# A change to a kernel

A Trainium2 kernel in raw Bass. Each change is traced through the code before it is run; then its result is given, and at the end why.

## The inputs

From the reference program:

~~~python
kernel_name = 'mk_pixart_seq_d4_seqx_r8_1edab1'
~~~

The reference program's inputs, by name, type and shape:

~~~text
x: float32 [16, 128, 128]
cond_1024: float32 [16, 128]
ctx_1024: float32 [16, 77, 128]
mask_BxS2_bf1: bool [16, 77]
mask_SxS_bk0: bool [128, 128]
L0_xcond_adaLN_W: float32 [128, 1152]
L0_xcond_adaLN_b: float32 [1152]
L0_xcond_norm1_w: float32 [128]
L0_xcond_qkv_W: float32 [128, 384]
L0_xcond_attn_out_W: float32 [128, 128]
L0_xcond_normc_w: float32 [128]
L0_xcond_cq_W: float32 [128, 128]
L0_xcond_ck_W: float32 [128, 128]
L0_xcond_cv_W: float32 [128, 128]
L0_xcond_co_W: float32 [128, 128]
L0_xcond_norm2_w: float32 [128]
L0_xcond_mlp_W1: float32 [128, 512]
L0_xcond_mlp_b1: float32 [512]
L0_xcond_mlp_W2: float32 [512, 128]
L0_xcond_mlp_b2: float32 [128]
L1_xcond_Wq: float32 [128, 128]
L1_xcond_bq: float32 [128]
L1_xcond_Wkv: float32 [128, 256]
L1_xcond_bkv: float32 [256]
L1_xcond_Wp: float32 [128, 128]
L1_xcond_bp: float32 [128]
L1_xcond_Wss_q: float32 [128, 256]
L1_xcond_bss_q: float32 [256]
L1_xcond_Wss_kv: float32 [128, 256]
L1_xcond_bss_kv: float32 [256]
L2_xcond_ada_w: float32 [128, 768]
L2_xcond_ada_b: float32 [768]
L2_xcond_qkv_w: float32 [128, 384]
L2_xcond_qkv_b: float32 [384]
L2_xcond_self_o_w: float32 [128, 128]
L2_xcond_self_o_b: float32 [128]
L2_xcond_norm2_g: float32 [128]
L2_xcond_norm2_b: float32 [128]
L2_xcond_q_w: float32 [128, 128]
L2_xcond_q_b: float32 [128]
L2_xcond_kv_w: float32 [128, 256]
L2_xcond_kv_b: float32 [256]
L2_xcond_cross_o_w: float32 [128, 128]
L2_xcond_cross_o_b: float32 [128]
L2_xcond_mlp_w1: float32 [128, 512]
L2_xcond_mlp_b1: float32 [512]
L2_xcond_mlp_w2: float32 [512, 128]
L2_xcond_mlp_b2: float32 [128]
L3_xcond_ln_gamma: float32 [128]
L3_xcond_ln_beta: float32 [128]
L3_xcond_Wq: float32 [128, 128]
L3_xcond_Wk: float32 [128, 128]
L3_xcond_Wv: float32 [128, 128]
L3_xcond_router_W: float32 [384, 3]
L3_xcond_router_b: float32 [3]
L3_xcond_e_w1: float32 [3, 384, 256]
L3_xcond_e_b1: float32 [3, 256]
L3_xcond_e_w2: float32 [3, 256, 128]
L3_xcond_e_b2: float32 [3, 128]
L3_xcond_gate_w1: float32 [384, 128]
L3_xcond_gate_b1: float32 [128]
L3_xcond_gate_w2: float32 [128, 128]
L3_xcond_gate_b2: float32 [128]
L3_xcond_out_w: float32 [128, 128]
L3_xcond_out_b: float32 [128]
~~~

## The kernel

This version passes the check below. Parts that the changes do not touch are left out, as marked.

~~~python
from contextlib import ExitStack
import numpy as np
import concourse.bass as bass
from concourse import mybir
F32 = mybir.dt.float32
BF16 = mybir.dt.bfloat16
U8 = mybir.dt.uint8
ACT = mybir.ActivationFunctionType
ALU = mybir.AluOpType
AX = mybir.AxisListType.X
B, T, D, C = 16, 128, 128, 77
H, HD = 16, 8
GB = 4
NS = 2
ITERS = B // (GB * NS)
N = GB * T
# ... lines 17 to 50 stand in the diff
       dict(kw=C, q="wq1", k="wkv1", v=None, bq="bq1", bk="bk1", o="wp1", row=R_P1, gate=None),
       dict(kw=T, q="qkv2", k=1, v=2, bq="qb2", bk="kb2", o="so2", row=R_S2, gate=3),
       dict(kw=C, q="q2", k="kv2", v=None, bq="cq2", bk="ck2", o="co2", row=R_C2, gate=None)]
KBLK = [W_AT["qkv0"] + 1, W_AT["ck0"], W_AT["wkv1"], W_AT["qkv2"] + 1, W_AT["kv2"]]
VBLK = [W_AT["qkv0"] + 2, W_AT["cv0"], W_AT["wkv1"] + 1, W_AT["qkv2"] + 2, W_AT["kv2"] + 1]
def norm_parts(k):
    return [(f"l{k}", "stat"), (f"l{k}", "apply"), (f"l{k}", "t")]
X3_PARTS = ["q", "k", "v", "s", "pt", "ev", "lg", "lt"] + [f"h{c}" for c in range(7)] + ["e0", "e1", "e2", "rt", "g", "y"]
BETWEEN = [
# ... lines 60 to 68 left out
JOBS = NAT * NS * GB
def merge(k, s_att, between, s_bet, first, last):
    out, done = [], 0
    for i in range(4 * GB):
        out.append(("A", (k * NS + s_att) * GB + i // 4, i % 4))
        upto = len(between) * (i - first + 1) // (last - first + 1) if first <= i <= last else (
            len(between) if i > last else 0)
        while done < upto:
# ... lines 77 to 87 stand in the diff
        for _job in ([_u[1] + "a", _u[1] + "b"] if _u in (("p0", "q"), ("p0", "k")) else [_u[1]]):
            LIN_AT[(_u[0], _s, _job)] = _n
            _n += 1
LIN_JOBS = _n
assert LIN_JOBS % 2 == 0
# ... lines 93 to 97 left out
GATED = ["o0", "o1", "m0", "o3", "m1", "x3"]
GATED_ORDER = [(u[0], s) for kind, u, s in UNITS if kind == "B" and u[1] == "y" and u[0] in GATED]
def norm_turn(it, k, s):
    return it * len(LN_ORDER) + LN_ORDER.index((k, s)) + 1
def gated_turn(it, st, s):
    return it * len(GATED_ORDER) + GATED_ORDER.index((st, s)) + 1
def job_turn(it, j, part=0, per=1):
    return it * (JOBS * per) + j * per + part + 1
def job_of(j):
# ... lines 107 to 113 stand in the diff
        def sb(name, shape, dt=F32):
            return ctx.enter_context(nc.sbuf_tensor(name, shape, dt))
        def ps(name, shape, dt=F32):
            return ctx.enter_context(nc.psum_tensor(name, shape, dt))
        def sem(name):
            return ctx.enter_context(nc.semaphore(name))
        lin = ps("lin", [128, 2, 512])
        sco = ps("sco", [128, 2, 512])
        sct = ps("sct", [128, 2, 512])
        avp = ps("avp", [128, 512])
        mtp = ps("mtp", [128, 1024], BF16)
        W = sb("W", [128, NW, 128])
        Wrot = sb("Wrot", [128, 2, 128])
        col = sb("col", [128, NCOL])
        rw = sb("rw", [128, 3, 3])
        rb = sb("rb", [3, 1])
        condT = sb("condT", [128, B])
        scondT = sb("scondT", [128, B])
        modv = sb("modv", [128, 21, B])
        tab = sb("tab", [128, NT, B])
        cosT = sb("cosT", [128, T])
        sinT = sb("sinT", [128, T])
        ident = sb("ident", [128, 128])
        identb = sb("identb", [128, 128], BF16)
        rowb = sb("rowb", [128, NR, 128], BF16)
        oneb = sb("oneb", [128, 512], BF16)
        ind48 = sb("ind48", [128, H])
        indb = sb("indb", [128, H, 128], BF16)
        onesp = sb("onesp", [128, 4, 32])
        mqk8 = sb("mqk8", [128, T], U8)
        mkq8 = sb("mkq8", [128, T], U8)
        mc8 = sb("mc8", [1, B * C], U8)
        mqk = sb("mqk", [128, T], BF16)
# ... lines 147 to 155 stand in the diff
            gbc.append(sb(f"gbc{s}", [128, GB, NG * 128]))
            tabg.append(sb(f"tabg{s}", [128, NT, GB]))
            mcg.append(sb(f"mcg{s}", [128, GB, C], BF16))
            mv.append(sb(f"mv{s}", [128, GB, 2]))
            bst.append(sb(f"bst{s}", [128, GB, 6]))
            rstd.append(sb(f"rstd{s}", [128, 2, GB]))
            xn.append(sb(f"xn{s}", [128, GB, D]))
            hT.append(sb(f"hT{s}", [128, N]))
            qT.append(sb(f"qT{s}", [128, N]))
            qb.append(sb(f"qb{s}", [128, N], BF16))
            kT.append(sb(f"kT{s}", [128, N]))
            Vp.append(sb(f"Vp{s}", [128, GB, H, 32]))
# ... lines 168 to 192 stand in the diff
        silu_done = sem("silu_done")
# ... lines 194 to 200 stand in the diff
        lin_free = [sem(f"lin_free{i}") for i in range(2)]
        ln_bn, ln_stats, ln_eps, ln_rstd, ln_xn = (sem(n) for n in ("ln_bn", "ln_stats", "ln_eps", "ln_rstd", "ln_xn"))
        rope_parts, rope_q, rope_k, qb_ready = (sem(n) for n in ("rope_parts", "rope_q", "rope_k", "qb_ready"))
        kbd_ready, kbb_ready = sem("kbd_ready"), sem("kbb_ready")
        s_full, s_free, m_ready, mhi_ready, m_split, mt_full, mt_ready = (sem(n) for n in (
            "s_full", "s_free", "m_ready", "mhi_ready", "m_split", "mt_full", "mt_ready"))
        st_full, st_free, av_full, rden_ready, av_free = (sem(n) for n in (
            "st_full", "st_free", "av_full", "rden_ready", "av_free"))
# ... lines 209 to 215 stand in the diff
            return W[:, a, :] if n == 1 else W[:, a:a + n, :]
        def c_(name, k=0):
            a = C_AT[name] + k
            return col[:, a:a + 1]
        def hold(eng):
            eng.nop(nofuse=True)
        def lin_ready(eng, it, st, s, job):
            eng.wait_ge(lin_full[lin_bank(st, s, job)], lin_turn(it, st, s, job))
        def lin_taken(eng, it, st, s, job):
            eng.wait_ge(lin_free[lin_bank(st, s, job)], lin_turn(it, st, s, job) + 1)
            hold(eng)
        def lin_ap(st, s, job, p=128):
            return lin[0:p, lin_bank(st, s, job), :]
        def diag(s, kw):
            v = Vp[s][0:kw]
            return bass.AP(tensor=v.tensor, offset=v.offset, ap=[list(v.ap[0]), [128, 16], [40, 4], [1, 8]])
        def res_ready(eng, it, st, s):
            before = {"l0": None, "l1": "o0", "l2": "o1", "l3": "m0", "l5": "o2", "l6": "o3", "l7": "o4", "l8": "m1"}[st]
            if before in GATED:
                eng.wait_ge(x_ready, gated_turn(it, before, s))
            elif before:
                lin_taken(eng, it, before, s, "y")
# ... lines 238 to 263 stand in the diff
                    base = it * (NS * GB) + s * GB
# ... lines 265 to 277 stand in the diff
                t = C if k == 4 else 128
                eps = 1e-6 if k in (5, 6, 7) else 1e-5
                pool.wait_ge(ln_stats, norm_turn(it, k, s))
                hold(pool)
                nc.gpsimd.tensor_scalar(rstd[s][0:t, 0, :], mv[s][0:t, :, 1], eps, None, ALU.add).then_inc(ln_eps, 1)
# ... lines 283 to 285 left out
            def keys(it, j, half):
# ... lines 287 to 296 left out
                nc.gpsimd.tensor_tensor(kbd[:, j % 3, h0:h0 + 8, 0:kw], k.broadcast_to([128, 8, kw]),
                                        hm[:, h0:h0 + 8].broadcast_to([128, 8, kw]), ALU.mult).then_inc(kbd_ready, 1)
            with pool.Fori(0, ITERS) as it:
                for kind, u, s in UNITS:
# ... lines 301 to 304 left out
                    elif kind == "A" and s in (0, 2) and u + 2 < JOBS:
                        keys(it, u + 2, s // 2)
                    elif kind == "B" and u[1] == "stat":
# ... lines 308 to 315 stand in the diff
                nc.scalar.activation(dst, src, ACT.Identity, **kw).then_inc(lin_free[lin_bank(st, s, job)], 1)
            def norm(it, k, s):
                st, t = f"l{k}", (C if k == 4 else 128)
                lin_ready(act, it, st, s, "t")
                src = lin_ap(st, s, "t")
                dst = hid[s][:, 5, :] if k == 4 else hT[s][:]
                for b in range(GB):
                    i = nc.scalar.activation(dst[:, b * t:(b + 1) * t], src[:, b * t:(b + 1) * t], ACT.Identity,
                                             bias=tabg[s][:, 2 * k + 1, b:b + 1], scale=tabg[s][:, 2 * k, b:b + 1])
                i.then_inc(lin_free[lin_bank(st, s, "t")], 1)
            def project(it, a, s, part):
                A, st = ATT[a], f"p{a}"
                if a > 0 and part != "v":
                    dst, n, bias = (qT, N, A["bq"]) if part == "q" else (kT, GB * A["kw"], A["bk"])
# ... lines 330 to 342 left out
            def mlp(it, k, s, c):
                st = f"m{k}"
                lin_ready(act, it, st, s, f"h{c}")
                nc.scalar.activation(hid[s][:, c, :], lin_ap(st, s, f"h{c}"), ACT.Gelu_apprx_tanh,
                                     bias=c_("m10" if k == 0 else "m12", c)).then_inc(
                                         lin_free[lin_bank(st, s, f"h{c}")], 1)
            def mixture(it, s, part):
# ... lines 350 to 352 left out
                elif part == "s":
# ... lines 354 to 358 left out
                    i.then_inc(lin_free[lin_bank(st, s, "s")], 1)
# ... lines 360 to 366 left out
                elif part[0] == "h":
                    c = int(part[1:])
                    lin_ready(act, it, st, s, part)
                    for b in range(GB):
                        i = nc.scalar.activation(hid[s][:, c, b * T:(b + 1) * T],
                                                 lin_ap(st, s, part)[:, b * T:(b + 1) * T],
                                                 ACT.Silu, bias=tabg[s][:, T_ANCHOR + c, b:b + 1])
                    i.then_inc(lin_free[lin_bank(st, s, part)], 1)
                elif part == "rt":
                    copy_out(it, st, s, "rt", oT[s][:], lin_ap(st, s, "rt"))
                elif part == "g":
                    lin_ready(act, it, st, s, "g")
                    nc.scalar.activation(hid[s][:, 5, :], lin_ap(st, s, "g"), ACT.Sigmoid).then_inc(
                        lin_free[lin_bank(st, s, "g")], 1)
            with act.Fori(0, ITERS) as it:
                for kind, u, s in UNITS:
                    if kind == "START":
                        for j, half in ((0, 0), (0, 1), (1, 0)):
                            narrow(it, j, half)
                    elif kind == "A":
                        if s == 0 and u + 1 < JOBS:
                            narrow(it, u + 1, 1)
                        exps(it, u, s)
                        if s == 3 and u + 2 < JOBS:
                            narrow(it, u + 2, 0)
                    elif kind == "B":
                        st, part = u
                        k = int(st[1:])
                        if u == ("l0", "t"):
# ... lines 396 to 405 left out
        def _(dve):
            v = nc.vector
            n_setup = [0]
            def chain(i):
                n_setup[0] += 1
                i.then_inc(setup_dve, 1)
                dve.wait_ge(setup_dve, n_setup[0])
            v.memset(rowb[:], 0.0).then_inc(lin_free[0], 1)
            for s in range(NS):
                v.memset(mcg[s][:], 0.0)
            v.memset(rden[:], 0.0).then_inc(lin_free[1], 1)
            v.memset(oneb[:], 1.0).then_inc(s_free, 2)
# ... lines 418 to 436 stand in the diff
                    for r, nm in enumerate(("g2", "b2") if k == 6 else ("gam", "bet")):
                        v.tensor_copy(tab[:, 2 * k + r, :], c_(nm).broadcast_to([128, B]))
                    continue
                shift, scale, wcol = site
                w = c_(wcol) if wcol else 1.0
                v.tensor_scalar(tab[:, 2 * k, :], modv[:, scale, :], 1.0, w, ALU.add, ALU.mult)
# ... lines 443 to 469 stand in the diff
                if k != 4:
                    res_ready(dve, it, f"l{k}", s)
                for b in range(GB):
                    i = v.bn_stats(bst[s][0:t, b, :], src[0:t, b, :])
                i.then_inc(ln_bn, 1)
                dve.wait_ge(ln_bn, norm_turn(it, k, s))
                hold(dve)
                for b in range(GB):
                    i = v.bn_aggr(mv[s][0:t, b, :], bst[s][0:t, b, :])
# ... lines 479 to 485 stand in the diff
                    i = v.tensor_scalar((ctxs if k == 4 else xn)[s][0:t, b, :], src[0:t, b, :], mv[s][0:t, b, 0:1],
                                        rstd[s][0:t, 1, b:b + 1], ALU.subtract, ALU.mult)
                i.then_inc(ln_xn, 1)
            def values(it, a, s):
                st, kw = f"p{a}", ATT[a]["kw"]
                lin_ready(dve, it, st, s, "v")
                v.tensor_copy(diag(s, kw), lin_ap(st, s, "v", kw).rearrange(
                    "p (c h d) -> p c h d", h=4, d=8)).then_inc(lin_free[lin_bank(st, s, "v")], 1)
            def project(it, a, s, part):
# ... lines 495 to 498 left out
                if a == 0:
                    r, dst, done = (0, qT, rope_q) if part == "q" else (1, kT, rope_k)
                    for u, (job, tbl) in enumerate(((part + "a", cosT), (part + "b", sinT))):
                        lin_ready(dve, it, st, s, job)
                        v.tensor_tensor(t1[s][:, 2 * r + u, :].rearrange("p (b t) -> p b t", b=GB),
                                        lin_ap(st, s, job).rearrange("p (b t) -> p b t", b=GB),
                                        tbl[:].unsqueeze(1).broadcast_to([128, GB, T]), ALU.mult).then_inc(
# ... lines 506 to 508 left out
                    v.tensor_tensor(dst[s][:], t1[s][:, 2 * r, :], t1[s][:, 2 * r + 1, :], ALU.add).then_inc(done, 1)
# ... lines 510 to 521 left out
            def split(it, j):
# ... lines 523 to 525 left out
                v.tensor_tensor(mhl[:, 32:48], mx[:], mhl[:, 0:16], ALU.subtract).then_inc(m_split, 1)
# ... lines 527 to 529 left out
            def normalise(it, j):
                _, s, b = job_of(j)
                n = job_turn(it, j)
                dve.wait_ge(av_full, n)
                v.reciprocal(rden[:], avp[:, T:2 * T]).then_inc(rden_ready, 1)
                dve.wait_ge(rden_ready, n)
                v.tensor_tensor(oT[s][:, b * T:(b + 1) * T], avp[:, 0:T], rden[:], ALU.mult).then_inc(av_free, 1)
            def add_result(it, st, s, gate):
                lin_ready(dve, it, st, s, "y")
                y = lin_ap(st, s, "y").rearrange("p (b d) -> p b d", b=GB)
                free = lin_free[lin_bank(st, s, "y")]
                if gate is None:
                    v.tensor_tensor(xs[s][:], xs[s][:], y, ALU.add).then_inc(free, 1)
# ... lines 543 to 550 stand in the diff
                if part == "q":
                    lin_ready(dve, it, st, s, "q")
                    v.tensor_copy(qT[s][:], lin_ap(st, s, "q")).then_inc(lin_free[lin_bank(st, s, "q")], 1)
                elif part == "v":
                    lin_ready(dve, it, st, s, "v")
                    v.tensor_copy(hid[s][0:C, 6, :], lin_ap(st, s, "v", C)).then_inc(lin_free[lin_bank(st, s, "v")], 1)
                elif part == "s":
                    lin_ready(dve, it, st, s, "s")
# ... lines 559 to 561 left out
                    v.tensor_scalar(mx3[s][:, 1, :], mx3[s][:, 0, :], -float(D) ** -0.5, None,
                                    ALU.mult).then_inc(x3_neg, 1)
                elif part == "pt":
                    lin_taken(dve, it, st, s, "s")
                    v.tensor_reduce(mx3[s][:, 2, :], xn[s][:, :, 0:C], AX, ALU.add).then_inc(x3_sum, 1)
# ... lines 567 to 569 left out
                    v.tensor_tensor(xn[s][:, :, 0:C], xn[s][:, :, 0:C],
                                    mx3[s][:, 3, :].unsqueeze(2).broadcast_to([128, GB, C]), ALU.mult).then_inc(x3_p, 1)
                    lin_ready(dve, it, st, s, "pt")
                    v.tensor_copy(oT[s][0:C, :], lin_ap(st, s, "pt", C)).then_inc(lin_free[lin_bank(st, s, "pt")], 1)
                elif part == "lt":
# ... lines 575 to 578 left out
                    v.tensor_tensor(pr3[s][:, 0], lt, mx3[s][:, 0, :].unsqueeze(2).broadcast_to([128, GB, 3]),
                                    ALU.subtract).then_inc(lin_free[lin_bank(st, s, "lt")], 1)
                elif part == "h2":
                    dve.wait_ge(r3_exp, one)
                    v.tensor_reduce(mx3[s][:, 1, :], pr3[s][:, 1], AX, ALU.add).then_inc(r3_sum, 1)
                    dve.wait_ge(r3_sum, one)
                    v.reciprocal(mx3[s][:, 2, :], mx3[s][:, 1, :]).then_inc(r3_rec, 1)
                    dve.wait_ge(r3_rec, one)
                    v.tensor_tensor(pr3[s][:, 2], pr3[s][:, 1], mx3[s][:, 2, :].unsqueeze(2).broadcast_to([128, GB, 3]),
# ... lines 588 to 598 stand in the diff
                        if e == 0:
                            i = v.tensor_scalar(xn[s][:, b, :], src[:, b * D:(b + 1) * D], p, None, ALU.mult)
                        else:
                            i = v.scalar_tensor_tensor(out=xn[s][:, b, :], in0=src[:, b * D:(b + 1) * D], scalar=p,
                                                       in1=xn[s][:, b, :], op0=ALU.mult, op1=ALU.add)
                    i.then_inc(lin_free[lin_bank(st, s, part)], 1)
                elif part == "y":
                    lin_taken(dve, it, st, s, "g")
                    add_result(it, st, s, hid[s][:, 5, :].rearrange("p (b d) -> p b d", b=GB))
            with dve.Fori(0, ITERS) as it:
                for kind, u, s in UNITS:
# ... lines 610 to 625 left out
                    elif kind == "B":
# ... lines 627 to 634 left out
                        elif st[0] in "om" and part == "y":
                            if st == "o0":
                                dve.wait_ge(g_in_s[s], it * 16 + 16)
                            g = gate_of.get(st)
                            add_result(it, st, s, None if g is None else gbc[s][:, :, g * 128:(g + 1) * 128])
                        elif st == "x3":
                            mixture(it, s, part)
# ... lines 642 to 662 stand in the diff
                i.then_inc(lin_full[lin_bank(st, s, job)], 1)
            def linear(it, st, s, job, parts, n, m=128):
                take(it, st, s, job)
                for c, (w, a) in enumerate(parts):
                    i = mm(lin_ap(st, s, job, m)[:, 0:n], w, a, start=(c == 0), stop=(c == len(parts) - 1))
                give(st, s, job, i)
            def tokens(it, st, s, job, src, wts, bias=None, t=T):
# ... lines 670 to 709 left out
            def scores(it, j, g):
                a, s, b = job_of(j)
                kw = ATT[a]["kw"]
                if b == 0 and g == 0:
                    pe.wait_ge(qb_ready, nth(it, a, s, NAT))
# ... lines 715 to 763 left out
            def outproj(it, a, s):
                pe.wait_ge(av_free, job_turn(it, (a * NS + s) * GB + GB - 1) + 1)
                tokens(it, f"o{a}", s, "y", [oT[s][:]], [wblk(ATT[a]["o"])], ATT[a]["row"])
            def mlp(it, k, s, part):
                st = f"m{k}"
                w1, w2 = ("m10", "m20") if k == 0 else ("m12", "m22")
# ... lines 770 to 778 left out
            def mixture(it, s, part):
# ... lines 780 to 814 left out
                elif part == "lt":
                    lin_taken(pe, it, st, s, "lg")
                    take(it, st, s, "lt")
                    hold(pe)
                    for b in range(GB):
                        i = nc.tensor.transpose(lin_ap(st, s, "lt")[:, 3 * b:3 * b + 3], lgT[s][:, b * T:(b + 1) * T],
                                                ident[0:3, 0:3])
                    give(st, s, "lt", i)
# ... lines 823 to 829 stand in the diff
                    for r in range(2):
                        lin_taken(pe, it, st, s, f"h{2 * e + r}")
# ... lines 832 to 839 stand in the diff
                elif part == "g":
                    lin_taken(pe, it, st, s, "h6")
                    tokens(it, st, s, "g", [hid[s][:, 6, :]], [wblk("g2")], R_GATE)
                elif part == "y":
                    lin_taken(pe, it, st, s, "rt")
                    tokens(it, st, s, "y", [oT[s][:]], [wblk("ow3")], R_OUT)
# ... lines 846 to 851 stand in the diff
                    elif kind == "A":
                        if s == 3 and u + 1 < JOBS:
# ... lines 854 to 864 left out
                    elif kind == "END":
                        av(it, JOBS - 1, 0)
                        av(it, JOBS - 1, 1)
# ... lines 868 to 875 stand in the diff
                            project(it, k, s, part)
                        elif st[0] == "o":
# ... lines 878 to 882 left out
def shape_constants():
# ... lines 884 to 891 left out
    onesp = np.zeros((128, 4, 32), np.float32)
# ... lines 893 to 895 left out
    return np.ascontiguousarray(cos), np.ascontiguousarray(sin), np.eye(128, dtype=np.float32), ind, onesp, hmask
def kernel(**inputs):
# ... lines 898 to 900 left out
    cos, sin, ident, ind, onesp, hmask = shape_constants()
    def blocks(w):
        r, c = w.shape[0] // 128, w.shape[1] // 128
        return w.reshape(r, 128, c, 128).transpose(1, 0, 2, 3).reshape(128, r * c, 128)
    e1, e2 = a["L3_xcond_e_w1"], a["L3_xcond_e_w2"]
    parts = {"ada0": a["L0_xcond_adaLN_W"], "qkv0": a["L0_xcond_qkv_W"], "ao0": a["L0_xcond_attn_out_W"],
             "cq0": a["L0_xcond_cq_W"], "ck0": a["L0_xcond_ck_W"], "cv0": a["L0_xcond_cv_W"],
             "co0": a["L0_xcond_co_W"], "m10": a["L0_xcond_mlp_W1"], "m20": a["L0_xcond_mlp_W2"],
             "wq1": a["L1_xcond_Wq"], "wkv1": a["L1_xcond_Wkv"], "wp1": a["L1_xcond_Wp"],
             "ssq": a["L1_xcond_Wss_q"], "sskv": a["L1_xcond_Wss_kv"], "ada2": a["L2_xcond_ada_w"],
# ... lines 911 to 927 stand in the diff
    modb = np.concatenate([b0[[0, 1, 3, 4, 6, 7]], a["L1_xcond_bss_q"].reshape(2, 128),
                           a["L1_xcond_bss_kv"].reshape(2, 128), b2[[0, 1, 3, 4]],
                           a["L3_xcond_e_b1"].reshape(6, 128), a["L3_xcond_gate_b1"].reshape(1, 128)])
    cparts = {"modb": modb, "n1": a["L0_xcond_norm1_w"], "nc": a["L0_xcond_normc_w"], "n2": a["L0_xcond_norm2_w"],
              "g2": a["L2_xcond_norm2_g"], "b2": a["L2_xcond_norm2_b"], "gam": a["L3_xcond_ln_gamma"],
              "bet": a["L3_xcond_ln_beta"], "bq1": a["L1_xcond_bq"], "bk1": a["L1_xcond_bkv"][:128],
              "bv1": a["L1_xcond_bkv"][128:], "qb2": a["L2_xcond_qkv_b"][:128], "kb2": a["L2_xcond_qkv_b"][128:256],
              "vb2": a["L2_xcond_qkv_b"][256:], "cq2": a["L2_xcond_q_b"], "ck2": a["L2_xcond_kv_b"][:128],
              "cv2": a["L2_xcond_kv_b"][128:], "m10": a["L0_xcond_mlp_b1"], "m12": a["L2_xcond_mlp_b1"]}
# ... lines 937 to 943 stand in the diff
    rb = np.ascontiguousarray(a["L3_xcond_router_b"].reshape(3, 1))
    m2, mc = a["mask_SxS_bk0"], a["mask_BxS2_bf1"]
# ... lines 946 to 952 stand in the diff
    nc = bacc.Bacc("TRN2", target_bir_lowering=False, num_devices=1)
    ins, args = {}, []
    for name, arr in arrays:
        ins[f"in_{name}"] = arr
        dt = U8 if arr.dtype == bool else mybir.dt.from_np(arr.dtype)
        args.append(nc.dram_tensor(f"in_{name}", arr.shape, dt, kind="ExternalInput").ap())
    out = nc.dram_tensor("out", (T, B, D), F32, kind="ExternalOutput").ap()
    build(nc, *args, out)
    r = run_bass_kernel_spmd(nc, [ins], core_ids=[0])
    return np.ascontiguousarray(r.results[0]["out"].transpose(1, 0, 2))
~~~

## The check

Each version is built for the chip and then run in the instruction-level simulator with its race detector on. The run must end, and the outputs must be finite and agree with the reference within bounds. A version can fail by a data race, a semaphore race, a deadlock, NaN or inf, wrong values, a read of memory that it has not written, or a refusal by the build. The simulator fills memory that was never written with NaN and refuses most reads of bytes that still belong to an earlier tile.

## Change 1, to the kernel above

~~~diff
--- before.py
+++ after.py
@@ -17,34 +17,36 @@
 NC = GB * C
 HALF = T // 2
 BIG = 2.0 ** 100
-W_PARTS = [("ada0", 9), ("ssq", 2), ("sskv", 2), ("ada2", 6), ("qkv0", 3), ("ao0", 1), ("cq0", 1), ("ck0", 1), ("cv0", 1), ("co0", 1), ("m10", 4),
-           ("m20", 4), ("wq1", 1), ("wkv1", 2), ("wp1", 1), ("qkv2", 3),
-           ("so2", 1), ("q2", 1), ("kv2", 2), ("co2", 1), ("m12", 4), ("m22", 4), ("q3", 1), ("k3", 1),
-           ("v3", 1), ("e1", 18), ("e2", 6), ("g1", 3), ("g2", 1), ("ow3", 1)]
-W_AT, _n = {}, 0
-for _name, _k in W_PARTS:
-    W_AT[_name] = _n
-    _n += _k
-NW = _n
+S_PARTS = [("ada0", 9), ("ssq", 2), ("sskv", 2), ("ada2", 6), ("e1a", 6), ("g1a", 1)]
+W_PARTS = [("qkv0", 3), ("wp1", 1), ("so2", 1), ("co2", 1), ("ck0", 1), ("cv0", 1), ("ao0", 1), ("cq0", 1),
+           ("co0", 1), ("wkv1", 2), ("m10", 4), ("m20", 4), ("wq1", 1), ("qkv2", 3), ("q2", 1), ("kv2", 2),
+           ("m12", 4), ("m22", 4), ("q3", 1), ("k3", 1), ("v3", 1), ("e1", 12), ("e2", 6), ("g1", 2), ("g2", 1),
+           ("ow3", 1)]
+NW_FIRST = 8
+def block_table(parts):
+    at, n = {}, 0
+    for name, k in parts:
+        at[name] = n
+        n += k
+    return at, n
+S_AT, NSW = block_table(S_PARTS)
+W_AT, NW = block_table(W_PARTS)
 C_PARTS = [("modb", 21), ("n1", 1), ("nc", 1), ("n2", 1), ("g2", 1), ("b2", 1), ("gam", 1), ("bet", 1),
            ("bq1", 1), ("bk1", 1), ("bv1", 1), ("qb2", 1), ("kb2", 1), ("vb2", 1), ("cq2", 1), ("ck2", 1),
            ("cv2", 1), ("m10", 4), ("m12", 4), ("hmask", 16)]
-C_AT, _n = {}, 0
-for _name, _k in C_PARTS:
-    C_AT[_name] = _n
-    _n += _k
-NCOL = _n
+C_AT, NCOL = block_table(C_PARTS)
 T_ANCHOR, T_COND, NT = 18, 25, 26
-MODS = ([(W_AT["ada0"] + c, 0) for c in (0, 1, 3, 4, 6, 7)] + [(W_AT["ssq"] + c, 1) for c in (0, 1)]
-        + [(W_AT["sskv"] + c, 1) for c in (0, 1)] + [(W_AT["ada2"] + c, 1) for c in (0, 1, 3, 4)]
-        + [(W_AT["e1"] + 6 * e + 4 + r, 0) for e in range(3) for r in range(2)] + [(W_AT["g1"] + 2, 0)])
+MODS = ([(S_AT["ada0"] + c, 0) for c in (0, 1, 3, 4, 6, 7)] + [(S_AT["ssq"] + c, 1) for c in (0, 1)]
+        + [(S_AT["sskv"] + c, 1) for c in (0, 1)] + [(S_AT["ada2"] + c, 1) for c in (0, 1, 3, 4)]
+        + [(S_AT["e1a"] + c, 0) for c in range(6)] + [(S_AT["g1a"], 0)])
 NORMS = [(0, 1, "n1"), (2, 3, "nc"), (4, 5, "n2"), (7, 6, None), (9, 8, None), (10, 11, None), None,
          (12, 13, None), None]
-GATES = [(W_AT["ada0"] + 2, 0), (W_AT["ada0"] + 5, 0), (W_AT["ada0"] + 8, 0), (W_AT["ada2"] + 2, 1),
-         (W_AT["ada2"] + 5, 1)]
+GATES = [(S_AT["ada0"] + 2, 0), (S_AT["ada0"] + 5, 0), (S_AT["ada0"] + 8, 0), (S_AT["ada2"] + 2, 1),
+         (S_AT["ada2"] + 5, 1)]
 NG = len(GATES)
 R_M0, R_P1, R_S2, R_C2, R_M2, R_OUT, R_GATE, R_E = 0, 1, 2, 3, 4, 5, 6, 7
 NR = 10
+FOLDED = [(R_P1, "bv1", "wp1"), (R_S2, "vb2", "so2"), (R_C2, "cv2", "co2")]
 NLN, NAT = 9, 5
 ATT = [dict(kw=T, q="qkv0", k=1, v=2, bq=None, bk=None, o="ao0", row=None, gate=0),
        dict(kw=C, q="cq0", k="ck0", v="cv0", bq=None, bk=None, o="co0", row=None, gate=1),
@@ -77,11 +79,24 @@
             out.append(("B", between[done], s_bet))
             done += 1
     return out
+def weave(a, b):
+    out, done = [], 0
+    for i, u in enumerate(b):
+        while done < len(a) * (i + 1) // len(b):
+            out.append(a[done])
+            done += 1
+        out.append(u)
+    return out
 UNITS = [("B", u, 0) for u in BETWEEN[0]] + [("START", None, None)]
+F0, F1, L1, F2, L2, F3, L3 = 2, 3, 10, 3, 10, 3, 15
+LATE = 28
 for _k in range(NAT):
-    UNITS += merge(_k, 0, BETWEEN[_k], 1, 0 if _k == 0 else 3, 10)
-    UNITS += merge(_k, 1, BETWEEN[_k + 1], 0, 3, 10 if _k + 1 < NAT else 15)
-UNITS += [("END", None, None)] + [("B", u, 1) for u in BETWEEN[NAT]]
+    UNITS += merge(_k, 0, BETWEEN[_k], 1, F0 if _k == 0 else F1, L1)
+    if _k + 1 < NAT:
+        UNITS += merge(_k, 1, BETWEEN[_k + 1], 0, F2, L2)
+    else:
+        UNITS += merge(_k, 1, BETWEEN[NAT][:-LATE], 0, F3, L3)
+UNITS += [("END", None, None)] + weave([("B", u, 0) for u in BETWEEN[NAT][-LATE:]], [("B", u, 1) for u in BETWEEN[NAT]])
 LIN_AT, _n = {}, 0
 for _kind, _u, _s in UNITS:
     if _kind == "B" and _u[1] not in ("stat", "apply"):
@@ -107,7 +122,7 @@
     return j // (NS * GB), j // GB % NS, j % GB
 def nth(it, k, s, kinds, b=0, per=1):
     return it * (kinds * NS * per) + (k * NS + s) * per + b + 1
-def build(nc, x_in, ctx_in, ctxT_in, condT_in, w_in, col_in, row_in, rw_in, rb_in, gb_in, mqk_in, mkq_in,
+def build(nc, x_in, ctx_in, ctxT_in, condT_in, ws_in, w_in, col_in, vcol_in, row_in, rw_in, rb_in, gb_in, mqk_in, mkq_in,
           mc_in, cos_in, sin_in, ident_in, ind_in, onesp_in, out):
     ctx = ExitStack()
     with ctx:
@@ -147,9 +162,10 @@
         mkq = sb("mkq", [128, T], BF16)
         mcb = sb("mcb", [1, B * C], BF16)
         mhalf = sb("mhalf", [128, GB])
-        xs, ctxs, ctxT, gbc, tabg, mcg = [], [], [], [], [], []
+        xin, xs, ctxs, ctxT, gbc, tabg, mcg = [], [], [], [], [], [], []
         mv, bst, rstd, xn, hT, qT, qb, kT, t1, Vp, oT, hid = [], [], [], [], [], [], [], [], [], [], [], []
         for s in range(NS):
+            xin.append(sb(f"xin{s}", [128, GB, D]))
             xs.append(sb(f"x{s}", [128, GB, D]))
             ctxs.append(sb(f"ctx{s}", [C, GB, D]))
             ctxT.append(sb(f"ctxT{s}", [128, GB, C]))
@@ -168,25 +184,26 @@
             oT.append(sb(f"oT{s}", [128, N]))
             hid.append(sb(f"hid{s}", [128, 7, N]))
             t1.append(hid[s][:, 0:4, :])
-        row = hid[0][0:1].rearrange("p c n -> p (c n)")[:, 0:NR * 128].rearrange("p (r d) -> p r d", r=NR)
-        rowr = hid[1][0:1].rearrange("p c n -> p (c n)")[:, 0:2 * NR * 128].rearrange("p (t r d) -> p t r d", t=2, r=NR)
+        WS = hid[1][:].rearrange("p c n -> p (c n)")[:, 0:NSW * 128].rearrange("p (k d) -> p k d", d=128)
+        row, row_left, row_left2 = (hid[0][0:NR, 4, i * D:(i + 1) * D] for i in range(3))
+        row_part = sb("row_part", [NR, 3, D], BF16)
+        vcol = hid[0][:, 5, 0:3 * NR].rearrange("p (c r) -> p c r", r=NR)
         mx3 = [sb(f"mx3{s}", [128, 4, GB]) for s in range(NS)]
         pr3 = [sb(f"pr3{s}", [128, 3, GB, 3]) for s in range(NS)]
         lgT = [sb(f"lgT{s}", [3, N]) for s in range(NS)]
         kbd = sb("kbd", [128, 3, H, 128])
         kbb = sb("kbb", [128, 2, H, 128], BF16)
-        rows3 = kbb[0:1].rearrange("p i h k -> p (i h k)")[:, 0:2 * NR * 128].rearrange("p (t r d) -> p t r d", t=2, r=NR)
-        P1 = sb("P1", [128, H, T])
-        P = [W[:, 0:H, :], P1[:]]
-        gbrow, grow = (P1[0:B, i * NG:(i + 1) * NG, :].rearrange("p g d -> p (g d)") for i in range(2))
+        P = [sb(f"P{i}", [128, H, T]) for i in range(2)]
+        gbrow, grow = (P[1][0:B, i * NG:(i + 1) * NG, :].rearrange("p g d -> p (g d)") for i in range(2))
         mx = sb("mx", [128, H])
         mhl = sb("mhl", [128, 128], BF16)
         mT = sb("mT", [128, T], BF16)
         rden = sb("rden", [128, T])
         gdram = nc.dram_tensor("gate_rows", (B, NG * 128), F32, kind="Internal").ap()
-        loaded = sem("loaded")
+        cond_in, consts_in, w_first_in, w_rest_in = (sem(n) for n in ("cond_in", "consts_in", "w_first_in", "w_rest_in"))
         gate_rows_out = sem("gate_rows_out")
         x_in_s = [sem(f"x_loaded{s}") for s in range(NS)]
+        ctx_in_s = [sem(f"ctx_loaded{s}") for s in range(NS)]
         g_in_s = [sem(f"gates_loaded{s}") for s in range(NS)]
         stored = [sem(f"stored{s}") for s in range(NS)]
         zeroed = sem("zeroed")
@@ -194,7 +211,7 @@
         mods_done, modv_done, tab_done = sem("mods_done"), sem("modv_done"), sem("tab_done")
         gates_mm, grow_done = sem("gates_mm"), sem("grow_done")
         setup_dve = sem("setup_dve")
-        rows_in = sem("rows_in")
+        rows_done, rows_in = sem("rows_done"), sem("rows_in")
         bias_mm = sem("bias_mm")
         group_tab = sem("group_tab")
         lin_full = [sem(f"lin_full{i}") for i in range(2)]
@@ -209,7 +226,7 @@
         x_ready = sem("x_ready")
         x3_max, x3_neg, x3_sum, x3_rec, x3_p = (sem(n) for n in ("x3_max", "x3_neg", "x3_sum", "x3_rec", "x3_p"))
         r3_max, r3_exp, r3_sum, r3_rec, r3_p = (sem(n) for n in ("r3_max", "r3_exp", "r3_sum", "r3_rec", "r3_p"))
-        NCONST = 18
+        NCOND, NCONST, NREST = 4, 13, 3
         gate_of = {"o0": 0, "o1": 1, "m0": 2, "o3": 3, "m1": 4}
         def wblk(name, k=0, n=1):
             a = W_AT[name] + k
@@ -238,26 +255,32 @@
         block = ctx.enter_context(nc.Block())
         @block.sync
         def _(sp):
-            for dst, src in ((condT, condT_in), (ident, ident_in), (col, col_in), (row, row_in), (rw, rw_in),
-                             (rb, rb_in), (gbrow, gb_in), (cosT, cos_in), (sinT, sin_in), (ind48, ind_in),
-                             (onesp, onesp_in), (mqk8, mqk_in), (mkq8, mkq_in), (mc8, mc_in)):
-                sp.dma_start(dst if dst is gbrow or dst is row else dst[:], src).then_inc(loaded, 16)
-            for i in range(4):
-                a, b = NW * i // 4, NW * (i + 1) // 4
-                sp.dma_start(W[:, a:b, :], w_in[:, a:b, :]).then_inc(loaded, 16)
-            sp.wait_ge(tab_done, 1)
-            sp.dma_start(rowb[1:3], rows3).then_inc(rows_in, 16)
-            sp.wait_ge(grow_done, 1)
-            sp.dma_start(gdram, grow).then_inc(gate_rows_out, 16)
-            sp.wait_ge(gate_rows_out, 16)
-            with sp.Fori(0, ITERS) as it:
+            for dst, src in ((condT[:], condT_in), (col[:], col_in), (WS[:, 0:13, :], ws_in[:, 0:13, :]),
+                             (WS[:, 13:NSW, :], ws_in[:, 13:NSW, :])):
+                sp.dma_start(dst, src).then_inc(cond_in, 16)
+            sp.dma_start(xin[0][:], x_in[:, 0:GB, :]).then_inc(x_in_s[0], 16)
+            for dst, src in ((ident[:], ident_in), (mqk8[:], mqk_in), (mkq8[:], mkq_in), (mc8[:], mc_in),
+                             (ind48[:], ind_in), (row, row_in), (vcol, vcol_in), (gbrow, gb_in), (cosT[:], cos_in),
+                             (sinT[:], sin_in), (onesp[:], onesp_in), (rw[:], rw_in), (rb[:], rb_in)):
+                sp.dma_start(dst, src).then_inc(consts_in, 16)
+            for s in range(1, NS):
+                sp.dma_start(xin[s][:], x_in[:, s * GB:(s + 1) * GB, :]).then_inc(x_in_s[s], 16)
+            def groups(it, more):
                 for s in range(NS):
                     base = it * (NS * GB) + s * GB
-                    sp.dma_start(xs[s][:], x_in[:, bass.ds(base, GB), :]).then_inc(x_in_s[s], 16)
-                    sp.dma_start(ctxs[s][:], ctx_in[:, bass.ds(base, GB), :]).then_inc(x_in_s[s], 16)
-                    sp.dma_start(ctxT[s][:], ctxT_in[:, bass.ds(base, GB), :]).then_inc(x_in_s[s], 16)
+                    sp.dma_start(ctxs[s][:], ctx_in[:, bass.ds(base, GB), :]).then_inc(ctx_in_s[s], 16)
+                    sp.dma_start(ctxT[s][:], ctxT_in[:, bass.ds(base, GB), :]).then_inc(ctx_in_s[s], 16)
+                sp.wait_ge(gate_rows_out, 16)
+                for s in range(NS):
+                    base = it * (NS * GB) + s * GB
                     gsrc = gdram[bass.ds(base, GB), :]
                     sp.dma_start(gbc[s][:], gsrc.partition_broadcast(128)).then_inc(g_in_s[s], 16)
+                if more:
+                    for s in range(NS):
+                        sp.wait_ge(x_ready, gated_turn(it, "o0", s))
+                        hold(sp)
+                        base = (it + 1) * (NS * GB) + s * GB
+                        sp.dma_start(xin[s][:], x_in[:, bass.ds(base, GB), :]).then_inc(x_in_s[s], 16)
                 for s in range(NS):
                     sp.wait_ge(x_ready, gated_turn(it, "x3", s))
                     hold(sp)
@@ -265,13 +288,17 @@
                     sp.dma_start(out[:, bass.ds(base, GB), :], xs[s][:]).then_inc(stored[s], 16)
                 for s in range(NS):
                     sp.wait_ge(stored[s], it * 16 + 16)
-                    hold(sp)
+                    if more:
+                        hold(sp)
+            with sp.Fori(0, ITERS - 1) as it:
+                groups(it, True)
+            groups(ITERS - 1, False)
         @block.gpsimd
         def _(pool):
             nc.gpsimd.memset(mhalf[:], -0.5).then_inc(zeroed, 1)
             for s in range(NS):
                 nc.gpsimd.memset(Vp[s][:], 0.0).then_inc(zeroed, 1)
-            pool.wait_ge(loaded, 16 * NCONST)
+            pool.wait_ge(cond_in, 16 * NCOND)
             pool.wait_ge(zeroed, 1 + NS)
             hm = col[:, C_AT["hmask"]:C_AT["hmask"] + H].unsqueeze(2)
             def norm(it, k, s):
@@ -308,8 +335,18 @@
                         norm(it, int(u[0][1:]), s)
         @block.scalar
         def _(act):
-            act.wait_ge(loaded, 16 * NCONST)
+            act.wait_ge(cond_in, 16 * NCOND)
             nc.scalar.activation(scondT[:], condT[:], ACT.Silu).then_inc(silu_done, 1)
+            act.dma_start(W[:, 0:NW_FIRST, :], w_in[:, 0:NW_FIRST, :]).then_inc(w_first_in, 16)
+            for i in range(NREST):
+                a, b = (NW_FIRST + (NW - NW_FIRST) * k // NREST for k in (i, i + 1))
+                act.dma_start(W[:, a:b, :], w_in[:, a:b, :]).then_inc(w_rest_in, 16)
+            act.wait_ge(grow_done, 1)
+            act.dma_start(gdram, grow).then_inc(gate_rows_out, 16)
+            act.wait_ge(rows_done, 1)
+            for i in range(3):
+                act.dma_start(rowb[i:i + 1], row_part[:, i, :]).then_inc(rows_in, 16)
+            act.wait_ge(consts_in, 16 * NCONST)
             def copy_out(it, st, s, job, dst, src, bias=None):
                 lin_ready(act, it, st, s, job)
                 kw = {} if bias is None else {"bias": bias}
@@ -418,19 +455,13 @@
             v.memset(mhl[:], 0.0).then_inc(st_free, 2)
             chain(v.memset(mx[:], 0.0))
             v.memset(mT[:], 0.0).then_inc(av_free, 1)
-            dve.wait_ge(loaded, 16 * NCONST)
+            dve.wait_ge(consts_in, 16 * NCONST)
             v.tensor_copy(identb[:], ident[:])
             v.tensor_copy(indb[:], ind48[:].unsqueeze(2).broadcast_to([128, H, 128]))
             for dst, src in ((mqk, mqk8), (mkq, mkq8), (mcb, mc8)):
                 v.tensor_scalar(dst[:], src[:], -1.0, BIG, ALU.add, ALU.mult)
-            for i in range(2):
-                wv = wblk("qkv0", i).rearrange("p (h t j) -> p h t j", t=2, j=4)
-                rv = Wrot[:, i, :].rearrange("p (h t j) -> p h t j", t=2, j=4)
-                v.tensor_scalar(rv[:, :, 0, :], wv[:, :, 1, :], -1.0, None, ALU.mult)
-                i_ = v.tensor_copy(rv[:, :, 1, :], wv[:, :, 0, :])
-            chain(i_)
             dve.wait_ge(mods_done, 1)
-            chain(v.tensor_tensor(modv[:], lin[:, 0, 0:21 * B].rearrange("p (c b) -> p c b", b=B),
+            chain(v.tensor_tensor(modv[:], sct[:, 0, 0:21 * B].rearrange("p (c b) -> p c b", b=B),
                                   col[:, 0:21].unsqueeze(2).broadcast_to([128, 21, B]), ALU.add))
             for k, site in enumerate(NORMS):
                 if site is None:
@@ -443,27 +474,36 @@
                 v.tensor_copy(tab[:, 2 * k + 1, :], modv[:, shift, :])
             v.tensor_copy(tab[:, T_ANCHOR:T_ANCHOR + 7, :], modv[:, 14:21, :])
             chain(v.tensor_copy(tab[:, T_COND, :], condT[:]))
+            dve.wait_ge(w_first_in, 16)
+            for i in range(2):
+                wv = wblk("qkv0", i).rearrange("p (h t j) -> p h t j", t=2, j=4)
+                rv = Wrot[:, i, :].rearrange("p (h t j) -> p h t j", t=2, j=4)
+                v.tensor_scalar(rv[:, :, 0, :], wv[:, :, 1, :], -1.0, None, ALU.mult)
+                i_ = v.tensor_copy(rv[:, :, 1, :], wv[:, :, 0, :])
+            i_.then_inc(tab_done, 1)
             dve.wait_ge(gates_mm, 1)
             for i in range(NG):
                 i_ = v.tensor_tensor(grow[:, i * 128:(i + 1) * 128],
-                                     (lin[0:B, 1, i * 128:(i + 1) * 128] if i < 4 else avp[0:B, 0:128]),
+                                     (sct[0:B, 1, i * 128:(i + 1) * 128] if i < 4 else avp[0:B, 0:128]),
                                      gbrow[:, i * 128:(i + 1) * 128], ALU.add)
             i_.then_inc(grow_done, 1)
             dve.wait_ge(bias_mm, 1)
-            for i, r in enumerate((R_P1, R_S2, R_C2)):
-                i_ = v.tensor_tensor(row[:, r, :], sco[0:1, 0, i * 128:(i + 1) * 128], row[:, r, :], ALU.add)
-            chain(i_)
-            chain(v.tensor_copy(rowb[0:1], row))
-            chain(v.tensor_tensor(rowr[:, 0], row, rowb[0:1], ALU.subtract))
-            chain(v.tensor_copy(rows3[:, 0], rowr[:, 0]))
-            chain(v.tensor_tensor(rowr[:, 1], rowr[:, 0], rows3[:, 0], ALU.subtract))
-            v.tensor_copy(rows3[:, 1], rowr[:, 1]).then_inc(tab_done, 1)
+            chain(v.tensor_tensor(row, sco[0:NR, 0, 0:128], row, ALU.add))
+            chain(v.tensor_copy(row_part[:, 0, :], row))
+            chain(v.tensor_tensor(row_left, row, row_part[:, 0, :], ALU.subtract))
+            chain(v.tensor_copy(row_part[:, 1, :], row_left))
+            chain(v.tensor_tensor(row_left2, row_left, row_part[:, 1, :], ALU.subtract))
+            v.tensor_copy(row_part[:, 2, :], row_left2).then_inc(rows_done, 1)
             def statistics(it, k, s):
                 t = C if k == 4 else 128
-                src = ctxs[s] if k == 4 else xs[s]
+                src = {0: xin, 4: ctxs}.get(k, xs)[s]
+                if k == 4:
+                    dve.wait_ge(ctx_in_s[s], it * 32 + 32)
+                    hold(dve)
                 if k == 0:
                     base = it * (NS * GB) + s * GB
-                    dve.wait_ge(x_in_s[s], it * 48 + 48)
+                    dve.wait_ge(x_in_s[s], it * 16 + 16)
+                    hold(dve)
                     v.tensor_copy(tabg[s][:], tab[:, :, bass.ds(base, GB)])
                     v.tensor_copy(mcg[s][0:1].rearrange("p b c -> p (b c)"),
                                   mcb[:, bass.ds(base * C, GB * C)]).then_inc(group_tab, 1)
@@ -479,7 +519,7 @@
                 i.then_inc(ln_stats, 1)
             def apply(it, k, s):
                 t = C if k == 4 else 128
-                src = ctxs[s] if k == 4 else xs[s]
+                src = {0: xin, 4: ctxs}.get(k, xs)[s]
                 dve.wait_ge(ln_stats, norm_turn(it, k, s))
                 dve.wait_ge(ln_rstd, norm_turn(it, k, s))
                 for b in range(GB):
@@ -543,8 +583,8 @@
                 else:
                     v.tensor_tensor(t1[s][:, 0, :].rearrange("p (b d) -> p b d", b=GB), y, gate, ALU.mult).then_inc(free, 1)
                     lin_taken(dve, it, st, s, "y")
-                    v.tensor_tensor(xs[s][:], xs[s][:], t1[s][:, 0, :].rearrange("p (b d) -> p b d", b=GB),
-                                    ALU.add).then_inc(x_ready, 1)
+                    v.tensor_tensor(xs[s][:], (xin if st == "o0" else xs)[s][:],
+                                    t1[s][:, 0, :].rearrange("p (b d) -> p b d", b=GB), ALU.add).then_inc(x_ready, 1)
             def mixture(it, s, part):
                 st = "x3"
                 one = nth(it, 0, s, 1)
@@ -588,11 +628,11 @@
                                     ALU.mult).then_inc(r3_p, 1)
                 elif part[0] == "e" and part != "ev":
                     e = int(part[1:])
-                    lin_ready(dve, it, st, s, part)
                     if e == 0:
                         dve.wait_ge(r3_p, one)
                     else:
                         lin_taken(dve, it, st, s, f"e{e - 1}")
+                    lin_ready(dve, it, st, s, part)
                     src = lin_ap(st, s, part)
                     for b in range(GB):
                         p = pr3[s][:, 2, b, e:e + 1]
@@ -642,21 +682,21 @@
         @block.tensor
         def _(pe):
             mm = nc.tensor.matmul
-            pe.wait_ge(loaded, 16 * NCONST)
+            pe.wait_ge(cond_in, 16 * NCOND)
             pe.wait_ge(silu_done, 1)
-            pe.wait_ge(lin_free[0], 1)
-            pe.wait_ge(lin_free[1], 1)
             for c, (blk, silu) in enumerate(MODS):
-                i = mm(lin[:, 0, c * B:(c + 1) * B], W[:, blk, :], (scondT if silu else condT)[:], start=True, stop=True)
+                i = mm(sct[:, 0, c * B:(c + 1) * B], WS[:, blk, :], (scondT if silu else condT)[:], start=True, stop=True)
             i.then_inc(mods_done, 1)
             for c, (blk, silu) in enumerate(GATES):
-                dst = lin[0:B, 1, c * 128:(c + 1) * 128] if c < 4 else avp[0:B, 0:128]
-                i = mm(dst, (scondT if silu else condT)[:], W[:, blk, :], start=True, stop=True)
+                dst = sct[0:B, 1, c * 128:(c + 1) * 128] if c < 4 else avp[0:B, 0:128]
+                i = mm(dst, (scondT if silu else condT)[:], WS[:, blk, :], start=True, stop=True)
             i.then_inc(gates_mm, 1)
-            for c, (cn, wn) in enumerate((("bv1", "wp1"), ("vb2", "so2"), ("cv2", "co2"))):
-                i = mm(sco[0:1, 0, c * 128:(c + 1) * 128], c_(cn), wblk(wn), start=True, stop=True)
+            pe.wait_ge(consts_in, 16 * NCONST)
+            pe.wait_ge(w_first_in, 16)
+            for c, (_, _, wn) in enumerate(FOLDED):
+                i = mm(sco[0:NR, 0, 0:128], vcol[:, c, :], wblk(wn), start=(c == 0), stop=(c == len(FOLDED) - 1))
             i.then_inc(bias_mm, 1)
-            pe.wait_ge(rows_in, 16)
+            pe.wait_ge(tab_done, 1)
             def take(it, st, s, job):
                 pe.wait_ge(lin_free[lin_bank(st, s, job)], lin_turn(it, st, s, job))
             def give(st, s, job, i):
@@ -823,7 +863,7 @@
                 elif part[0] == "h":
                     c = int(part[1:])
                     e, r = c // 2, c % 2
-                    w0, w1 = (wblk("e1", 6 * e + r), wblk("e1", 6 * e + 2 + r)) if c < 6 else (wblk("g1", 0), wblk("g1", 1))
+                    w0, w1 = (wblk("e1", 4 * e + r), wblk("e1", 4 * e + 2 + r)) if c < 6 else (wblk("g1", 0), wblk("g1", 1))
                     linear(it, st, s, part, [(w0, h), (w1, ev)], N)
                 elif part[0] == "e":
                     e = int(part[1:])
@@ -832,8 +872,8 @@
                     tokens(it, st, s, part, [hid[s][:, 2 * e + r, :] for r in range(2)],
                            [wblk("e2", 2 * e + r) for r in range(2)], R_E + e)
                 elif part == "rt":
+                    lin_taken(pe, it, st, s, "e2")
                     take(it, st, s, "rt")
-                    lin_taken(pe, it, st, s, "e2")
                     for b in range(GB):
                         i = nc.tensor.transpose(lin_ap(st, s, "rt")[:, b * T:(b + 1) * T], xn[s][:, b, :], ident[:])
                     give(st, s, "rt", i)
@@ -846,6 +886,8 @@
             with pe.Fori(0, ITERS) as it:
                 for kind, u, s in UNITS:
                     if kind == "START":
+                        pe.wait_ge(rows_done, 1)
+                        pe.wait_ge(rows_in, 48)
                         for g in range(4):
                             scores(it, 0, g)
                         turn(it, 0)
@@ -868,8 +910,12 @@
                     elif kind == "B":
                         st, part = u
                         k = int(st[1:])
-                        if u == ("l0", "t") or u == ("p1", "k"):
+                        if u == ("p1", "k"):
                             pe.wait_ge(group_tab, nth(it, 0, s, 1))
+                            pe.wait_ge(ctx_in_s[s], it * 32 + 32)
+                            hold(pe)
+                            if s == 1:
+                                pe.wait_ge(w_rest_in, 16 * NREST)
                         if part == "t":
                             norm(it, k, s)
                         elif st[0] == "p":
@@ -911,17 +957,14 @@
              "qkv2": a["L2_xcond_qkv_w"], "so2": a["L2_xcond_self_o_w"], "q2": a["L2_xcond_q_w"],
              "kv2": a["L2_xcond_kv_w"], "co2": a["L2_xcond_cross_o_w"], "m12": a["L2_xcond_mlp_w1"],
              "m22": a["L2_xcond_mlp_w2"], "q3": a["L3_xcond_Wq"], "k3": a["L3_xcond_Wk"], "v3": a["L3_xcond_Wv"],
-             "g1": a["L3_xcond_gate_w1"], "g2": a["L3_xcond_gate_w2"], "ow3": a["L3_xcond_out_w"]}
-    wl = []
-    for name, n in W_PARTS:
-        if name == "e1":
-            wl += [blocks(e1[e]) for e in range(3)]
-        elif name == "e2":
-            wl += [blocks(e2[e]) for e in range(3)]
-        else:
-            wl.append(blocks(parts[name]))
-            assert wl[-1].shape[1] == n
-    w = np.ascontiguousarray(np.concatenate(wl, axis=1))
+             "g2": a["L3_xcond_gate_w2"], "ow3": a["L3_xcond_out_w"]}
+    parts = {name: blocks(v) for name, v in parts.items()}
+    parts.update(e1=np.concatenate([blocks(e1[e][:256]) for e in range(3)], axis=1),
+                 e1a=np.concatenate([blocks(e1[e][256:]) for e in range(3)], axis=1),
+                 g1=blocks(a["L3_xcond_gate_w1"][:256]), g1a=blocks(a["L3_xcond_gate_w1"][256:]),
+                 e2=np.concatenate([blocks(e2[e]) for e in range(3)], axis=1))
+    assert all(parts[name].shape[1] == n for name, n in S_PARTS + W_PARTS)
+    ws, w = (np.ascontiguousarray(np.concatenate([parts[name] for name, _ in p], axis=1)) for p in (S_PARTS, W_PARTS))
     def cols(v):
         return v.reshape(-1, 128).T
     b0, b2 = a["L0_xcond_adaLN_b"].reshape(9, 128), a["L2_xcond_ada_b"].reshape(6, 128)
@@ -937,7 +980,10 @@
     col = np.ascontiguousarray(np.concatenate([hmask if n == "hmask" else cols(cparts[n]) for n, _ in C_PARTS], axis=1))
     row = np.ascontiguousarray(np.stack([a["L0_xcond_mlp_b2"], a["L1_xcond_bp"], a["L2_xcond_self_o_b"],
                                          a["L2_xcond_cross_o_b"], a["L2_xcond_mlp_b2"], a["L3_xcond_out_b"],
-                                         a["L3_xcond_gate_b2"], *a["L3_xcond_e_b2"]])[None])
+                                         a["L3_xcond_gate_b2"], *a["L3_xcond_e_b2"]]))
+    vcol = np.zeros((128, len(FOLDED), NR), np.float32)
+    for c, (r, name, _) in enumerate(FOLDED):
+        vcol[:, c, r] = cparts[name]
     gb = np.concatenate([b0[2], b0[5], b0[8], b2[2], b2[5]])
     gb = np.ascontiguousarray(np.broadcast_to(gb[None], (B, NG * 128)))
     rw = np.ascontiguousarray(a["L3_xcond_router_W"].reshape(3, 128, 3).transpose(1, 0, 2))
@@ -946,7 +992,7 @@
     arrays = [("x", np.ascontiguousarray(a["x"].transpose(1, 0, 2))),
               ("ctx", np.ascontiguousarray(a["ctx_1024"].transpose(1, 0, 2))),
               ("ctxT", np.ascontiguousarray(a["ctx_1024"].transpose(2, 0, 1))),
-              ("condT", np.ascontiguousarray(a["cond_1024"].T)), ("w", w), ("col", col), ("row", row), ("rw", rw),
+              ("condT", np.ascontiguousarray(a["cond_1024"].T)), ("ws", ws), ("w", w), ("col", col), ("vcol", vcol), ("row", row), ("rw", rw),
               ("rb", rb), ("gb", gb), ("mqk", np.ascontiguousarray(m2)), ("mkq", np.ascontiguousarray(m2.T)),
               ("mc", np.ascontiguousarray(mc.reshape(1, B * C))), ("cos", cos), ("sin", sin),
               ("ident", ident), ("ind", ind), ("onesp", onesp)]
~~~

### Trace

1. The diff, hunk by hunk.
- Weight tables: W is split into S_PARTS (26 blocks) and W_PARTS (61 blocks), with NW_FIRST=8. MODS and GATES index S_AT, and FOLDED is new.
- UNITS: the first window now starts at 2 instead of 0, and the last 28 units of group 0 are woven with BETWEEN[5] of group 1.
- build: adds ws_in and vcol_in.
- Buffers: adds xin, row_part and P[0]. WS lies in hid[1], row and vcol lie in hid[0], and gbrow/grow lie in P[1].
- Semaphores: loaded becomes cond_in, consts_in, w_first_in and w_rest_in. ctx_in_s and rows_done are added.
- SP: loads are reordered and the prologue wait on gate_rows_out moves inside groups.
- ACT: now issues the weight, gate-row and bias-row DMAs.
- DVE: modv and the first four gates come from sct, row splitting uses 10 partitions, and l0 and o0 read xin.
- PE: setup writes sct, some waits move, and e1 is indexed by 4*e.
- Host: arrays are repacked.

2. Space and extents. WS needs 26*128=3328 columns and hid[1] has 7*512=3584. W shrinks by 26*512=13312 bytes per partition. P[0] adds 4096, xin adds 4096 and row_part adds 768, so the total falls. row, row_left and row_left2 end at column 384 of slot 4, and vcol takes 30 columns of slot 5.

3. Are the weights present when read? The first eight blocks are qkv0 (0-2), wp1 3, so2 4, co2 5, ck0 6 and cv0 7. DVE waits `w_first_in` before Wrot, and PE waits it before FOLDED. The rest is waited at `("p1","k")` with s == 1. The BETWEEN lists are left out, so their exact contents cannot be checked. The blocks chosen as first match p0 and p1 k/v for group 0.

4. Values of the fold. vcol[:, c, r] is nonzero only in column r, so three accumulating matmuls into sco[0:10, 0, 0:128] give v.T@W in rows 1, 2 and 3 and zero elsewhere. start is set on c=0 only. DVE adds row at the same ten partitions. The three-part bf16 split lands in rowb[0], rowb[1] and rowb[2], 1280 elements each. For experts, e1 keeps 4 blocks each: 4*e+r and 4*e+2+r match blocks(e1[e][:256]) of 2 by 2. e1a supplies the six condition blocks in MODS order.

5. PSUM at setup. MODS fill sct bank 0 up to column 336. GATES fill bank 1 with 512 columns, plus avp. DVE reads bank 0 after mods_done while PE writes bank 1, so the banks differ. The next PE writes to sct, sco and avp come at START or later, behind `pe.wait_ge(rows_done, 1)`. DVE increments that after all its reads. Closed.

6. Start-up cycle? ACT issues w_first before it waits grow_done. DVE needs consts_in, mods_done, w_first_in and gates_mm. PE needs cond_in, silu_done, consts_in and w_first_in. None of these waits on work behind ACT's wait, so there is no cycle. DVE reads col and condT only after mods_done, which follows PE's cond_in wait.

7. Aliases in hid. WS is overwritten by DVE rope for s=1 after DVE's gates_mm wait, and by ACT after grow_done. vcol is last read before bias_mm, and ACT passes rows_done later. Both are ordered.

8. xin and xs over the two trips. x_in_s[s] reaches 16 for it=0. In SP's trip 0, x_ready at o0 precedes the reload of xin[s], whose increment makes 32, and DVE waits it*16+16. o0 is the last reader of xin. In trip 1, o0 overwrites xs[s] while the out DMA of trip 0 read it. SP waits stored[s] >= 16, then issues gbc, and DVE waits g_in_s >= 32 at o0. Ordered. ctxs reloads also follow both x3 waits and the stored waits.

9. Weave. A group-0 unit at index i of the last 28 is always emitted before group 1's same part, since BETWEEN[5] of group 1 is at least as long. The shared r3 and x3 counts nth = 2*it+1, then 2*it+2, therefore stay in order. GATED_ORDER and LIN_AT are derived from UNITS. The moved e and rt waits refer to work already issued earlier, so no hang.

10. P[1] aliasing. `gbrow, grow = (P[1][0:B, ...])` places the gate rows at partitions 0-15, columns 0-1279 of the 8*128-wide P[1]; is that extent legal? `i * NG:(i + 1) * NG` with i=0,1 and NG=5 gives 10 head slots against H. H is 16 in the header, so P is [128, 16, 128].

11. That corrects two numbers above: P[0] adds 16*512=8192 bytes, not 4096, and the growth is 8192+4096+768=13056 against 13312 saved. The total still falls by 256 bytes. grow occupies slots 5-9 and the extent is legal.

12. Who orders grow's DMA read against the probabilities written to P[1]? The read is `act.dma_start(gdram, grow).then_inc(gate_rows_out, 16)`. Before the change SP waited gate_rows_out before issuing any x load, so every job came after it. Now the x_in_s and ctx_in_s loads are issued before that wait. Its only printed waiter is `sp.wait_ge(gate_rows_out, 16)` ahead of gbc, and g_in_s is first waited by DVE at o0 "y", whose outproj needs av_free of job 3. Job 1 would use the second P buffer well before that. The exps body is left out, so its index and waits cannot be quoted; two buffers alternating by job is the evident use.

13. Could another semaphore cover it? PE waits rows_in >= 48 at START. Those three DMAs are issued after the grow DMA on the same ACT queue, but none waits gate_rows_out. The Trainium skill's DMA page says completion is not FIFO per issuing engine and that only a DMA's full count shows it done. The grow DMA has 16 partitions and spreads over 16 engines, while a row DMA has an outer size of 10 and uses ten. So rows_in says nothing about the last six engines' reads. w_rest_in belongs to DMAs issued earlier. No printed wait orders the read of grow before the P[1] write.

14. Weighing. Values, space, PSUM and the loop-carried buffers hold up. An open place is P[1] at job 1 of the first trip: a write after a DMA read without a wait on gate_rows_out. In time the DMA probably finishes first, so values would be right and only the race detector would object. A detector that treats one queue as ordered would accept it through rows_in. The forecast is a data race on P[1], with moderate confidence.

Verdict before the run: it fails with a data race (chance of passing: 48 in 100).

### Result

The version failed with a data race.

~~~text
RaceCondition: Single-core race (core 0)
WRITE(P1) without proper synchronization with prior op READ(P1) that updates gate_rows_out to 16, but this WRITE only waited on gate_rows_out >= 0. The prior op is SDMA packets on HWDGE queue of Activation (qActDynamicHW) engines 0,1,2,3,4,5,6,7,8,9,10,11,12,13,14,15 (#4 on engine 0).
Prior Instruction I-665 : ACT DMACopy wait:S[grow_done]>=1 out=[dt.float32@gate_rows_set:[[640, 16], [1, 640]]] in=[dt.float32@P1_set+640:[[2048, 16], [1, 640]]] queue=qActDynamicHW mode=Copy oob_is_err=True cce_op=AluOpType.bypass single_packet=False ant_dge_precooked=True  update:S[gate_rows_out]+=16
Current Instruction I-741 : ACT Activation wait:S[st_full]>=R[Activation_tmp_738] out=[dt.float32@P1_set+512:[[2048, 128], [1, 512]]] in=[dt.float32@sct_set+512:[[1024, 128], [1, 512]], 0, 0.3535533905932738, 0] func=ActivationFunctionType.Exp  update:S[st_free]++1
~~~

## Trying a fix

Step 12 already found this: I-665 is the DMA into `gdram` that reads `grow` in `P1` and raises `gate_rows_out` to 16, and ACT's Exp I-741 writes `P1` having waited for 0. The repair must put that full count before ACT's first probabilities.

~~~diff
--- before.py
+++ after.py
@@ -347,4 +347,5 @@
             for i in range(3):
                 act.dma_start(rowb[i:i + 1], row_part[:, i, :]).then_inc(rows_in, 16)
+            act.wait_ge(gate_rows_out, 16)
             act.wait_ge(consts_in, 16 * NCONST)
             def copy_out(it, st, s, job, dst, src, bias=None):
~~~

ACT is the writer of `P1`, so one wait before its loop orders every Exp after the read of `grow`. The DMA needs only `grow_done`, already waited, so no cycle arises; the row DMAs are issued first. Only that DMA raises `gate_rows_out`, once, so 16 is exact and SP's wait stays valid. No space changes. The risk is a second race hidden by the first, in the left-out bodies or the rearranged loads of the second trip. Chance of passing: 82 in 100.

The patched version passed the check.

The run confirms that waiting for the gate DMA's full count before ACT's loop cures the race; the patched version was not run on a chip. The cause's "before ACT's first probabilities" asks too much: the count is needed only before the first Exp that writes `grow`'s slots in `P1`. The wait may thus hold a job that uses the other buffer. It could also stand at ACT's `START`. That ACT alone writes the probabilities in `P1` rests on the left-out `exps` body; the message and the pass fit it. The rearranged start-up loads stay.

## Why change 1 failed

The deciding rule is from the Trainium skill's DMA page: issue is not completion, and a DMA's own full count shows that it has finished with its bytes. Within one ring a later DMA's write does come after an earlier DMA's read, but nothing is ordered across engines, so a later DMA's count covers those reads only on the rings where it posts its increment, which on ACT's queue are those where it moves data. Before the change `sp.wait_ge(gate_rows_out, 16)` stood ahead of every x and ctx load, so every job came after it.

On a chip. A chip has the same unordered pair and could store overwritten gate rows; how often the timing allows it is not run.

The trace in hindsight. The forecast was right, with the right cause. Step 12 decided it, and step 13 correctly refused rows_in as cover: engines 10-15 carry no row data. Step 2 is false in "P[0] adds 4096": with H = 16 it is 16*128*4 = 8192 bytes. Step 11 already corrects this, and 13312 - 13056 = 256 stands. Step 10's "8*128-wide P[1]" is the same slip, and that step itself mends it by finding H = 16.

Step 12 guessed the unprinted exps body ("two buffers alternating by job"). The message confirms that an Exp writes P1 but does not name the job, so job 1 remains an inference. Step 14's "probably finishes first" was a guess that no run shows. Steps 3, 5 and 9 partly rest on left-out lines. The pass of the patched version settles, for the simulator only, the doubts about the weave, xin reuse and moved waits.

To carry over. When start-up loads are moved ahead of a wait on a DMA's completion, list every buffer that DMA still reads through an alias, and find for each later writer a chain of waits that leads back to that DMA's own full count. The full count of a later DMA on the same queue can stand in for it, where the first DMA only reads the buffer, only if the later one posts its increment on every ring that carries those reads; here it does not.
